# A change to a kernel

A Trainium2 kernel in Tile. Each change is traced through the code before it is run; then its result is given, and at the end why.

## The inputs

The reference program's inputs, by name, type and shape:

~~~text
x: float32 [8, 512, 256]
ctx_768: float32 [8, 64, 192]
mask_BxS2_bk0: bool [8, 64]
mask_BxS_bf1: bool [8, 512]
mask_BxS2_bf1: bool [8, 64]
L0_xattn_W_q: float32 [256, 512]
L0_xattn_W_k: float32 [192, 512]
L0_xattn_W_v: float32 [192, 512]
L0_xattn_W_o: float32 [512, 256]
L0_xattn_b_o: float32 [256]
L0_ffn_expert_sel: float32 [16, 256]
L0_ffn_keys: float32 [16, 256, 64]
L0_ffn_values: float32 [16, 64, 256]
L0_ffn_route_scale: float32 [1]
L1_xattn_Wq: float32 [256, 128]
L1_xattn_Wk: float32 [192, 128]
L1_xattn_Wv: float32 [192, 256]
L1_xattn_W_film_in: float32 [256, 512]
L1_xattn_b_film_in: float32 [512]
L1_xattn_W_film_out: float32 [256, 512]
L1_xattn_b_film_out: float32 [512]
L1_xattn_g_norm_in: float32 [256]
L1_xattn_b_norm_in: float32 [256]
L1_xattn_g_norm_out: float32 [256]
L1_xattn_b_norm_out: float32 [256]
L1_xattn_g_ffn: float32 [256]
L1_xattn_b_ffn: float32 [256]
L1_xattn_W1: float32 [256, 1024]
L1_xattn_b1: float32 [1024]
L1_xattn_W2: float32 [1024, 256]
L1_xattn_b2: float32 [256]
L1_xattn_log_dt: float32 [256]
L1_xattn_A_re: float32 [256, 64]
L1_xattn_A_im: float32 [256, 64]
L1_xattn_C_re: float32 [256, 64]
L1_xattn_C_im: float32 [256, 64]
L1_xattn_D_skip: float32 [256]
L1_xattn_mod_gate: float32 []
L1_ffn_gate_w: float32 [8, 256]
L1_ffn_ln_gamma: float32 [256]
L1_ffn_ln_beta: float32 [256]
L1_ffn_fc1s: float32 [8, 1024, 256]
L1_ffn_b1s: float32 [8, 1024]
L1_ffn_fc2s: float32 [8, 256, 1024]
L1_ffn_b2s: float32 [8, 256]
~~~

## The kernel

This version passes the check below. Parts that the changes do not touch are left out, as marked.

~~~python
import math
from types import SimpleNamespace
from contextlib import ExitStack
import concourse.bass as bass
import concourse.tile as tile
from concourse import mybir
from concourse._compat import with_exitstack
from concourse.masks import make_identity
F32 = mybir.dt.float32
I32 = mybir.dt.int32
U8 = mybir.dt.uint8
F16 = mybir.dt.float16
# ... lines 13 to 15 left out
AX = mybir.AxisListType
PSUM = bass.MemoryType.PSUM
DRAM = bass.MemoryType.DRAM
P = 128
B, S, D = 8, 512, 256
NT = B * S
TPB = S // P
NTILE = NT // P
SC, DC = 64, 192
H0, H1 = 8, 4
NE0, NE1 = 16, 8
FF = 1024
NF = FF // P
# ... lines 29 to 31 left out
CAP = NT // NE1
NQ = CAP // P
ROW = D + NE1
# ... lines 35 to 39 left out
IN_TIME = (0, 1, 3, 2)
SEARCH_ROUNDS = 13
BUILD_STEPS = 159
ROUND = 12582912.0
INV2PI = 1.0 / (2.0 * math.pi)
PI_A = 6.28125
PI_B = 2.0 * math.pi - PI_A
SIN_MAX = 3.1415925
LN2_A = 0.693359375
LN2_B = math.log(2.0) - LN2_A
@with_exitstack
def xattn_ffn_two_layers(ctx: ExitStack, tc: tile.TileContext, a: dict, out: bass.AP):
    nc = tc.nc
# ... lines 53 to 67 stand in the diff
        t = p.tile(shape, dtype, name=name)
        (eng or nc.sync).dma_start(t, src)
        return t
    def spread_row(p, name, src, eng=None):
        return load(p, name, src.partition_broadcast(P), [P, src.shape[0]], F32, eng)
    def bcast(ap, shape):
        return ap.to_broadcast(shape)
    def tiles(b):
        return slice(b * TPB, (b + 1) * TPB)
    xr = a["x"].rearrange("(t p) d -> p t d", p=P)
    outr = out.rearrange("(t p) d -> p t d", p=P)
    mid_x = dram.tile([NT, D], F32, name="mid_x")
    midr = mid_x.rearrange("(t p) d -> p t d", p=P)
    tab = dram.tile([NT, ROW], F32, name="tab")
    tabr = tab.rearrange("(t p) d -> p t d", p=P)
    ident = const.tile([P, P], F32, name="ident")
    make_identity(nc, ident)
    ident_h = const.tile([P, P], BF16, name="ident_h")
    nc.vector.tensor_copy(ident_h, ident)
    mhalf = const.tile([P, 1], F32, name="mhalf")
    nc.gpsimd.memset(mhalf, -0.5)
    Kf = const.tile([P, 12, D], F32, name="Kf")
    scores = const.tile([P, NTILE, NE1], F32, name="scores")
    def key_bias(p, src, name):
        m8 = p.tile([P, B * SC], U8, name=name + "_u8")
        nc.scalar.dma_start(m8, src.partition_broadcast(P))
        mb = p.tile([P, B * SC], F32, name=name)
        nc.vector.tensor_scalar(mb, m8, 1.0, FMAX, ALU.subtract, ALU.mult)
        return mb
    def inv_sqrt(dst, var):
# ... lines 98 to 107 stand in the diff
            nc.vector.bn_stats(st, src)
            nc.vector.bn_aggr(self.mv[:, t, :], st)
# ... lines 110 to 118 stand in the diff
                nc.gpsimd.tensor_tensor(r2, r2, self.mv[:, sl, 1], ALU.mult)
                inv_sqrt(r2, r2)
        def apply(self, dst, src, t):
# ... lines 122 to 146 stand in the diff
            due += [(t0 + (t1 - t0) * (k + 0.5) / n, i) for k in range(n)]
        for _, i in sorted(due):
            next(parts[i][0], None)
        for p in parts:
            assert next(p[0], "done") == "done", p
    def two_layers(first, rhs):
        acc = [ps_o() for _ in range(TPB // 2)]
        for f in range(NF):
            h = first(f)
            yield
# ... lines 157 to 162 left out
                    stop=(f == NF - 1 and j % 2 == 1),
                )
            yield
        return [v.rearrange("p (i d) -> p i d", i=2) for v in acc]
    eb = pool(ctx, "early_b")
    kblk = eb.tile([P, B, H1, SC], F32, name="kblk")
    nc.gpsimd.memset(kblk, 0.0)
    V1T = eb.tile([P, 2, B * SC], F32, name="V1T")
    sr, sl = ExitStack(), ExitStack()
    fw = pool(sr, "f0_c", side="right")
# ... lines 173 to 182 stand in the diff
    with ExitStack() as s0:
        wp = pool(s0, "a0_w")
        ctxT = load(wp, "ctxT", a["ctxT"].rearrange("(c p) s -> p c s", c=2), [96, 2, B * SC], eng=nc.scalar)
        wk = load(wp, "wk", a["Wk0"].rearrange("(c p) n -> p c n", c=2), [96, 2, 512], eng=nc.scalar)
        wqT = load(wp, "wqT", a["WqT0"].rearrange("(c p) n -> p c n", p=P), [P, 4, D], eng=nc.scalar)
        wv = load(wp, "wv", a["Wv0"].rearrange("(c p) n -> p c n", c=2), [96, 2, 512])
# ... lines 189 to 195 stand in the diff
        keys = load(fw, "keys", a["keys"].rearrange("(k p) n -> p k n", p=P), [P, 2, FF])
        vals = load(fw, "vals", a["vals"].rearrange("(c p) n -> p c n", p=P), [P, NF, D])
        selT = load(fw, "selT", a["selT"].rearrange("(k p) n -> p k n", p=P), [P, 2, NE0])
# ... lines 199 to 204 stand in the diff
                mm(ps, [(w[:, c, m * P : (m + 1) * P], ctxT[:, c, :]) for c in range(2)])
                nc.scalar.copy(dst[:, m, :], ps)
        for h in range(H0):
            r0 = 64 * (h % 2)
            for dq in range(2):
                ps = ps_m()
                mm(ps, [(wqT[r0 : r0 + 64, h // 2, dq * P : (dq + 1) * P], kT[r0 : r0 + 64, h // 2, :])])
                nc.vector.tensor_copy(M0[:, dq, :, h, :], ps.rearrange("p (b j) -> p b j", b=B))
        for b in range(B):
            for hp in range(2):
                ps = ps_m()
                for g in range(2):
                    for r0 in (0, 64):
                        c = 2 * hp + g
                        mm(
                            ps[r0 : r0 + 64, g * D : (g + 1) * D],
                            [(vT[r0 : r0 + 64, c, b * SC : (b + 1) * SC], wo[r0 : r0 + 64, c, :])],
                        )
                nc.vector.tensor_copy(VO[:, b, 2 * hp : 2 * hp + 2, :], ps.rearrange("p (g d) -> p g d", g=2))
        ps = ps_m()
        mm(ps, [(wk1[:, c, :], ctxT[:, c, :]) for c in range(2)])
        for h in range(H1):
            r = slice(32 * h, 32 * h + 32)
            nc.scalar.copy(kblk[r, :, h, :], ps[r].rearrange("p (b j) -> p b j", b=B))
        for m in range(2):
# ... lines 230 to 235 stand in the diff
        nc.gpsimd.iota(sp_i, [[1, NE0], [0, 64]], base=3 * NE0, channel_multiplier=-1)
        nc.vector.tensor_scalar(sp_i, sp_i, NE0 - 1, None, ALU.bitwise_and)
        nc.vector.tensor_scalar(spread.rearrange("p f n -> p (f n)"), sp_i, 0.0, None, ALU.is_equal)
    def conv_kernel(stack):
        kg = pool(stack, "kg")
        shp = [P, D]
        dskip = kg.tile([1, D], F32, name="dskip")
        Kt = kg.tile([P, TPB, D], F32, name="Kt")
        jv = kg.tile([P, 32], F32, name="jv")
        hv = kg.tile([P, 16], F32, name="hv")
# ... lines 246 to 256 left out
        def reduced(k, w):
            ts(k, w, INV2PI, ROUND, ALU.mult, ALU.add)
            yield
            ts(k, k, ROUND, None, ALU.subtract)
# ... lines 261 to 266 left out
        def params():
# ... lines 268 to 270 left out
            nc.gpsimd.memset(ph[0:64], math.pi / 2)
# ... lines 272 to 274 left out
            kts.append(pool(stack, "kt"))
        def params_in(kp):
# ... lines 277 to 283 left out
            ts(k, ldt, 1.0 / math.log(2.0), ROUND, ALU.mult, ALU.add)
            ts(k, k, ROUND, None, ALU.subtract)
# ... lines 286 to 300 left out
            nc.scalar.activation(em1, av, AF.Tanh, scale=0.5)
# ... lines 302 to 319 left out
            tt(er, er, q, ALU.subtract)
# ... lines 321 to 325 left out
            tt(nr, nr, t1, ALU.subtract)
# ... lines 327 to 343 left out
            tt(dci, dci, t1, ALU.subtract)
# ... lines 345 to 351 left out
        def u_part(c):
# ... lines 353 to 355 left out
            dsl = slice(d0, d0 + n)
            def per_d(v):
                return bcast(v[:, dsl].unsqueeze(2), shape)
            hb = bcast(hv.unsqueeze(1), shape)
# ... lines 360 to 383 left out
        def v_part(c):
# ... lines 385 to 387 left out
            dsl = slice(d0, d0 + n)
            def per_d(v):
                return bcast(v[:, dsl].unsqueeze(2), shape)
            jb = bcast(jv.unsqueeze(1), shape)
# ... lines 392 to 405 left out
            ps = ps_m()
            for d in range(n):
                mm(ps[0:32, d * 16 : (d + 1) * 16], [(e[:, d, :], U[:, (d0 + d) % (D // 2), :])])
# ... lines 409 to 411 left out
        def transform():
            FW = []
            for j, name in enumerate(("k_e", "k_w", "k_c", "k_k")):
                FW.append(kts[0].tile([P, 1024], F32, name=name))
                nc.sync.dma_start(FW[-1], a["FW"].rearrange("(j p) k -> p j k", p=P)[:, j, :])
            tt(Kt[0:1, 0, :], Kt[0:1, 0, :], dskip, ALU.add)
            for f in range(8):
                ps = ps_m()
                mm(ps[:, :D], [(FW[j][:, f * P : (f + 1) * P], Kt[:, j, :]) for j in range(TPB)])
                nc.scalar.copy(Kf[:, f, :], ps[:, :D])
                yield
            nc.vector.tensor_copy(Kf[:, 8:12, :], Kf[:, 0:4, :])
            nc.vector.tensor_copy(Kf[0:1, 8, :], Kf[0:1, 4, :])
            nc.vector.memset(Kf[0:1, 4, :], 0.0)
        yield from params()
        for half in range(2):
            for c in (2 * half, 2 * half + 1):
                yield from u_part(c)
            for c in range(4 * half, 4 * half + 4):
                yield from v_part(c)
# ... lines 432 to 455 stand in the diff
            sc = a0t.tile([P, H0, SC], F32, name="sc", bufs=4)
# ... lines 457 to 463 stand in the diff
            )
            mx = small.tile([P, H0], F32, name="mx0")
            nc.vector.tensor_reduce(mx, sc, AX.X, ALU.max)
            nc.vector.tensor_tensor(sc, sc, bcast(mx.unsqueeze(2), [P, H0, SC]), ALU.subtract)
            nc.scalar.activation(sc, sc, AF.Exp)
            sm = small.tile([P, H0], F32, name="sm0")
            nc.vector.tensor_reduce(sm, sc, AX.X, ALU.add)
            nc.vector.reciprocal(sm, sm)
# ... lines 472 to 484 stand in the diff
        scs = {}
        for j in range(TPB + 2):
            if j < TPB:
                scs[j] = weights(j)
                yield
            if j > 1:
                values(j - 2, scs.pop(j - 2))
                yield
        n_f0.close(b)
# ... lines 494 to 515 stand in the diff
        wrk = f0t.tile([P, TPB, NP], F32, name="wrk")
        for j in range(TPB):
            nc.vector.max(m8[:, j, :], lg[:, j, :])
        nc.vector.memset(m8[:, :, KTOP0:8], PAD)
        for j in range(TPB):
            nc.vector.match_replace(wrk[:, j, :], m8[:, j, :], lg[:, j, :], 2.0 * PAD)
        sel = f0t.tile([P, TPB, NE0], F32, name="sel")
        nc.vector.tensor_tensor(sel, wrk[:, :, 0:NE0], lg[:, :, 0:NE0], ALU.not_equal)
        nc.vector.tensor_tensor(w, w, sel, ALU.mult)
        sm = small.tile([P, TPB], F32, name="sm1")
# ... lines 526 to 554 stand in the diff
            nc.vector.tensor_tensor(h, h, wB, ALU.mult)
            return h
        for i, acc in enumerate((yield from two_layers(first, vals))):
            pair = xb[:, 2 * i : 2 * i + 2, :]
            nc.vector.tensor_tensor(pair, acc, pair, ALU.add)
            for j in (2 * i, 2 * i + 1):
                n_a1.rows(xb[:, j, :], b * TPB + j)
        n_a1.close(b)
        nc.sync.dma_start(midr[:, tiles(b), :], xb)
    build = conv_kernel(sl)
# ... lines 565 to 570 stand in the diff
        sl.close()
        ns.xb_p = pool(sx, "xb", 4)
# ... lines 573 to 578 stand in the diff
        ns.tm = a1c.tile([P, NTILE], F32, name="tm")
        nc.vector.tensor_scalar(ns.tm, tm8, 1.0 / H1, None, ALU.mult)
        with ExitStack() as st:
            tmp = pool(st, "a1_w")
            gb = [spread_row(tmp, n, a[n]) for n in ("g_in", "b_in")]
            ns.films = {
                "in": film_weights(tmp, "W_fi", "b_fi", "Fin", gb),
                "out": film_weights(tmp, "W_fo", "b_fo", "Fout"),
            }
        ns.FX = load(a1c, "FX", a["FX"].rearrange("(j p) k -> p j k", p=P), [P, 2, 1024])
        ns.a1t = pool(s2l, "a1_t", 2)
        ns.cvt = pool(s2l, "cv_t", 2)
    def dense():
        sr.close()
        late = pool(s2r, "late", side="right")
        ns.IW = load(late, "IW", a["IW"].rearrange("(f p) t -> p f t", p=P), [P, 8, 2 * P])
        ns.w1 = load(late, "w1", a["W1"].rearrange("(k p) n -> p k n", p=P), [P, 2, FF])
        ns.w2 = load(late, "w2", a["W2"].rearrange("(c p) n -> p c n", p=P), [P, NF, D])
        ns.gff = load(late, "gff", a["g_ffn"], [P, 2])
        ns.bff = load(late, "bff", a["b_ffn"], [P, 2])
        ns.b1 = load(late, "b1", a["b1"], [P, NF])
        ns.b2 = spread_row(late, "b2", a["b2"])
# ... lines 601 to 606 stand in the diff
        w = load(ns.a1c, name + "_w", a[wname].rearrange("(k p) n -> p k n", p=P), [P, 2, 2 * D])
        brow = ns.a1c.tile([65, 2 * D], F32, name=name + "_b")
        nc.sync.dma_start(brow[64:65, :], a[bname].rearrange("(o d) -> o d", o=1))
        nc.vector.tensor_scalar(brow[64:65, :], brow[64:65, :], ns.gate[64:65, :], None, ALU.mult)
        nc.vector.tensor_scalar(brow[64:65, :D], brow[64:65, :D], 1.0, None, ALU.add)
        nc.vector.tensor_scalar(w, w, ns.gate, None, ALU.mult)
        if gb is not None:
            for rows, v in ((slice(0, P), w), (slice(64, 65), brow[64:65].unsqueeze(1))):
                n = rows.stop - rows.start
                s, h = v[:, :, :D], v[:, :, D:]
                g, b_ = (bcast(t[rows].unsqueeze(1), [n, v.shape[1], D]) for t in gb)
                t = tmp.tile([P, 2, D], F32, name=name + "_t")[rows, : v.shape[1]]
                nc.vector.tensor_tensor(t, s, b_, ALU.mult)
                nc.vector.tensor_tensor(h, h, t, ALU.add)
                nc.vector.tensor_tensor(s, s, g, ALU.mult)
# ... lines 622 to 628 stand in the diff
        nc.gpsimd.tensor_copy(F[64:65, :], brow[64:65, :])
        return F
    xbs, xis, ams = {}, {}, {}
    def attend1(b):
# ... lines 633 to 643 stand in the diff
        yield
# ... lines 645 to 651 stand in the diff
            )
            sc = ns.a1t.tile([P, H1, SC], F32, name="sc1", bufs=5)
# ... lines 654 to 660 stand in the diff
            )
            scs.append(sc)
        yield
        for j in range(TPB):
            t = b * TPB + j
            sc = scs[j]
            wrk = ns.a1t.tile([P, H1, SC], F32, name="wrk1", bufs=3)
            top = ns.a1t.tile([P, H1, KTOP1], F32, name="top", bufs=3)
            sm = small.tile([P, H1], F32, name="sm2")
            nmx = small.tile([P, H1], F32, name="nmx")
# ... lines 671 to 679 left out
            nc.vector.tensor_tensor(wrk, wrk, sc, ALU.not_equal)
            for h in range(H1):
                nc.scalar.activation(
                    top[:, h, :], top[:, h, :], AF.Exp, bias=nmx[:, h : h + 1], accum_out=sm[:, h : h + 1]
                )
                nc.scalar.activation(sc[:, h, :], sc[:, h, :], AF.Exp, bias=nmx[:, h : h + 1])
            nc.vector.reciprocal(sm, sm)
            nc.vector.tensor_scalar(sm, sm, ns.tm[:, t : t + 1], None, ALU.mult)
            nc.gpsimd.tensor_tensor(wrk, wrk, bcast(sm.unsqueeze(2), [P, H1, SC]), ALU.mult)
            nc.gpsimd.tensor_tensor(sc, sc, wrk, ALU.mult)
# ... lines 690 to 696 stand in the diff
        nc.scalar.copy(amT[0:SC, :], pa[0:SC, :])
# ... lines 698 to 706 stand in the diff
    KfX = Kf[:, 4:12, :].rearrange("p (c f) d -> p f c d", c=2)
    def convolve(b):
        xb, xi, amT = xbs[b], xis[b], ams.pop(b)
        Fout = film("out", b)
        fold = [ns.cvt.tile([P, 2, D], F32, name="fold%d" % i, bufs=1) for i in range(2)]
        nc.vector.tensor_tensor(fold[0], xi[:, 0:2, :], xi[:, 2:4, :], ALU.add)
        nc.gpsimd.tensor_tensor(fold[1], xi[:, 0:2, :], xi[:, 2:4, :], ALU.subtract)
# ... lines 714 to 720 stand in the diff
                    [
                        (ns.FX[:, h, (4 * c + f) * P : (4 * c + f + 1) * P], fold[(c + f // 2) % 2][:, h, :])
                        for h in range(2)
                    ],
                )
            xf = ps.rearrange("p (c d) -> p c d", c=2)
            for o, (kk, op) in enumerate(((Kf8, ALU.subtract), (KfX, ALU.add))):
                t = ns.cvt.tile([P, 2, D], F32, name="t%d" % o)
                nc.vector.tensor_tensor(t, xf, kk[:, f], ALU.mult)
                y = ns.cvt.tile([P, D], F32, name="yf", bufs=10)
                nc.gpsimd.tensor_tensor(y, t[:, 0, :], t[:, 1, :], op)
# ... lines 732 to 738 stand in the diff
            even = ns.cvt.tile([P, D], F32, name="even")
            nc.scalar.copy(even, ps[:, :D])
            for j, op in ((h, ALU.add), (h + 2, ALU.subtract)):
                t = b * TPB + j
                yv = ns.cvt.tile([P, D], F32, name="yv")
# ... lines 744 to 750 stand in the diff
                nc.gpsimd.tensor_tensor(xi[:, j, :], yv, u, ALU.add)
                n_f1.rows(xi[:, j, :], t)
                yield
# ... lines 754 to 770 stand in the diff
            return g
        for i, acc in enumerate((yield from two_layers(first, ns.w2))):
            pair = xi[:, 2 * i : 2 * i + 2, :]
            nc.vector.tensor_tensor(pair, acc, pair, ALU.add)
            for j in (2 * i, 2 * i + 1):
                n_out.rows(xi[:, j, :], b * TPB + j)
        n_out.close(b)
    def settle(b):
        xb, xi = xbs[b], xis[b]
        for j in range(TPB):
            t = b * TPB + j
            r = ns.zt_p.tile([P, D], F32, name="r_out", bufs=2)
            n_out.apply(r, xi[:, j, :], t)
            nc.gpsimd.tensor_tensor(r, r, ns.gout, ALU.mult)
            nc.gpsimd.tensor_tensor(r, r, ns.bout, ALU.add)
            nc.vector.tensor_tensor(xb[:, j, :], xb[:, j, :], r, ALU.add)
            n_z.rows(xb[:, j, :], t)
            yield
        n_z.close(b)
# ... lines 790 to 814 stand in the diff
        for i, j in enumerate(IN_TIME[2:]):
            nc.gpsimd.tensor_copy(zt[:, j, D:], scores[:, b * TPB + 2 + i, :])
        nc.sync.dma_start(tabr[:, sl, :], zt)
    def once(action):
        action()
        yield
    T2 = 8.0
# ... lines 822 to 833 stand in the diff
        parts += [
            (attend1(b), 20, t + 0.05, t + 1),
            (convolve(b), 12, t + 1.2, t + 2.2),
            (dense1(b), 18, t + 2.25, t + 3.25),
            (settle(b), 5, t + 3.3, t + 3.45),
            (offer(b), 2, t + 3.7, t + 3.9),
        ]
    parts.append((once(s2l.close), 1, T2 + B + 1.25, T2 + B + 1.25))
    emit(parts)
    s2r.close()
    sx.close()
    last = pool(ctx, "last")
    gam = load(last, "gam", a["gamma"], [P, 2])
    bet = load(last, "bet", a["beta"], [P, 2])
    bb1 = load(last, "bb1", a["b1s"], [P, NE1 * NF])
    bb2 = last.tile([P, NE1, D], F32, name="bb2")
# ... lines 850 to 852 left out
    tok = last.tile([P, NTILE], F32, name="tok")
    tok4 = tok.rearrange("p (b i) -> p b i", i=TPB)
    for i, j in enumerate(IN_TIME):
        nc.gpsimd.iota(
            tok4[:, :, i],
            [[S, B]],
# ... lines 859 to 876 left out
    nc.vector.tensor_scalar(same_i, same_i, NE1 - 1, None, ALU.bitwise_and)
# ... lines 878 to 881 left out
    step = last.tile([P, SEARCH_ROUNDS, 3], F32, name="step")
    for r in range(SEARCH_ROUNDS):
        nc.vector.tensor_scalar(step[:, r, :], third, 2.0 ** (-1 - 2 * r), None, ALU.mult)
    wpool = pool(ctx, "fc_w", 2)
    def fc_weights(e):
        f1 = wpool.tile([P, 2, FF], F32, name="fc1")
        nc.sync.dma_start(f1, a["fc1T"][e].rearrange("(k p) n -> p k n", p=P))
        f2 = wpool.tile([P, NF, D], F32, name="fc2")
        nc.sync.dma_start(f2, a["fc2T"][e].rearrange("(c p) n -> p c n", p=P))
        return f1, f2
# ... lines 892 to 898 stand in the diff
    thr = last.tile([P, 1], F32, name="thr")
    nc.vector.memset(thr, 0.0)
    for r in range(SEARCH_ROUNDS):
        cand = small.tile([P, 3], F32, name="cand")
        nc.vector.tensor_scalar(cand, step[:, r, :], thr, None, ALU.add)
        cnt = small.tile([P, 3], F32, name="cnt")
        for i in range(3):
            ge = small.tile([P, 2 * P], F16, name="ge")
            nc.vector.tensor_scalar(
                ge, sT, cand[:, i : i + 1], None, ALU.is_ge, ALU.add, accum_out=cnt[:, i : i + 1]
            )
        cnt_h = small.tile([P, 3], F16, name="cnt_h")
        nc.vector.tensor_copy(cnt_h, cnt)
        pso = ps_o()
        mm(pso[:, :3], [(same, cnt_h)])
        ok = small.tile([P, 3], F32, name="ok")
        taken = small.tile([P, 1], F32, name="taken")
        nc.vector.tensor_scalar(ok, pso[:, :3], CAP - 0.5, None, ALU.is_ge, ALU.add, accum_out=taken)
# ... lines 917 to 923 stand in the diff
    slot = last.tile(shp, F16, name="slot")
    tokq = last.tile([P, NE1, NTILE, NQ], F16, name="tokq")
    with ExitStack() as s7:
        sp = pool(s7, "sel_p")
        cat = sp.tile([P, 2, NE1, NTILE], F16, name="cat")
        tb = sp.tile([P, NE1], F32, name="tb")
        nc.vector.tensor_copy(tb, pst[:, :NE1])
        tbb = bcast(tb.unsqueeze(2), shp)
        nc.vector.tensor_tensor(cat[:, 0], by_e, tbb, ALU.is_gt)
        nc.vector.tensor_tensor(cat[:, 1], by_e, tbb, ALU.is_equal)
        catf = cat.rearrange("p g e t -> p (g e t)")
        total = ps_m()
        mm(total, [(ones_h, catf)])
        within = ps_m()
        cat4 = catf.rearrange("p (n i) -> p n i", i=TPB)
        within4 = within.rearrange("p (n i) -> p n i", i=TPB)
        mm(within4[:, :, 0:2], [(behind, cat4[:, :, 0:2])])
        mm(within4[:, :, 2:4], [(behind_m, cat4[:, :, 2:4])])
        seg = sp.tile([P, 2 * NE1, NTILE], F32, name="seg")
        nc.gpsimd.memset(seg, 1.0)
        nc.gpsimd.memset(seg[:, :, 0:1], 0.0)
        run = sp.tile([P, 2, NE1, NTILE], F32, name="run")
# ... lines 946 to 949 left out
        pos2 = sp.tile([P, 2, NE1, NTILE], F32, name="pos2")
        pos2f = pos2.rearrange("p g e t -> p (g e t)")
        nc.vector.tensor_tensor(pos2f, runf, within, ALU.add)
        nc.vector.tensor_tensor(
            pos2[:, 1], pos2[:, 1], bcast(run[:, 0, :, NTILE - 1 : NTILE], shp), ALU.add
        )
        nc.vector.scalar_tensor_tensor(pos2f, pos2f, OUT_OF_LIST, catf, ALU.subtract, ALU.mult)
        pos = sp.tile(shp, I32, name="pos")
        nc.vector.scalar_tensor_tensor(pos, pos2[:, 0], OUT_OF_LIST, pos2[:, 1], ALU.add, ALU.add)
        part = sp.tile([P, 2, NE1, NTILE], I32, name="part")
# ... lines 960 to 962 left out
        tkb = bcast(tok.unsqueeze(1), shp)
# ... lines 964 to 967 left out
    wk2 = pool(ctx, "x_t", 2)
    yp = pool(ctx, "x_y", 3 * NQ)
    def listed(e):
        hot = wk2.tile([P, NTILE, P], F16, name="hot")
        nc.vector.tensor_tensor(
            hot,
            bcast(iota_a.unsqueeze(1), [P, NTILE, P]),
            bcast(slot[:, e, :].unsqueeze(2), [P, NTILE, P]),
# ... lines 976 to 978 left out
        mm(pso[:, :NQ], [(hot[:, t, :], tokq[:, e, t, :]) for t in range(NTILE)])
        idx = wk2.tile([P, NQ], I32, name="idx", bufs=3)
        nc.vector.tensor_scalar(idx, pso[:, :NQ], TOK_SHIFT, None, ALU.add)
        ys = []
        for q in range(NQ):
# ... lines 984 to 987 left out
                in_=tab[:, :],
                in_offset=bass.IndirectOffsetOnAxis(ap=idx[:, q : q + 1], axis=0),
            )
            ys.append(y)
        return idx, ys
    lists = {0: listed(0)}
    for e in range(NE1):
        f1, f2 = fcs.pop(e)
        if e + 1 < NE1:
            lists[e + 1] = listed(e + 1)
# ... lines 998 to 1004 stand in the diff
            mm(ps, [(f1[:, k, f * P : (f + 1) * P], yT[:, k, :]) for k in range(2)])
            c = e * NF + f
            nc.scalar.activation(gT[:, f, :], ps, AF.Gelu_apprx_tanh, bias=bb1[:, c : c + 1])
        for q in range(NQ):
            pso = ps_o()
            mm(pso[:, :D], [(gT[:, f, q * P : (q + 1) * P], f2[:, f, :]) for f in range(NF)])
            o = wk2.tile([P, D], F32, name="o", bufs=2 * NQ)
            nc.vector.tensor_tensor(o, pso[:, :D], bb2[:, e, :], ALU.add)
            nc.vector.tensor_scalar(o, o, ys[q][:, D + e : D + e + 1], None, ALU.mult)
            nc.gpsimd.indirect_dma_start(
# ... lines 1015 to 1020 left out
        if e + 2 < NE1:
            fcs[e + 2] = fc_weights(e + 2)
def _places():
    import numpy as np
    p = np.arange(P)
    return np.concatenate([p, P + p, S - 1 - p, S - P - 1 - p])
def _dft():
    import numpy as np
    n = 2 * S
    t = np.arange(S, dtype=np.float64)[:, None]
    k = np.concatenate([np.arange(0, S, 2), np.arange(1, S, 2)])
    ki = k.copy()
    ki[0] = S
# ... lines 1034 to 1036 left out
    fw[:, S] = np.where(np.arange(S) % 2 == 0, 1.0, -1.0)
    h = 2.0 * np.arange(S // 2, dtype=np.float64)[:, None] + 1.0
# ... lines 1039 to 1041 left out
    w = np.full(2 * S, 2.0 / n)
    w[0] = w[S] = 1.0 / n
    iw = fx.T * w[:, None]
    return [np.ascontiguousarray(v.astype(np.float32)) for v in (fw, fx, iw)]
def _layout(i):
    import numpy as np
    i = {k: np.asarray(v) for k, v in i.items()}
    def c(v):
        return np.ascontiguousarray(v)
    def cols(v):
        return c(v.reshape(-1, P).T)
    def twice(v):
        return c(np.concatenate([v.T, v.T], axis=0))
    fw, fx, iw = _dft()
# ... lines 1056 to 1061 stand in the diff
        "tmask": cols(i["mask_BxS_bf1"][:, place]),
        "WqT0": c(i["L0_xattn_W_q"].T),
        "Wk0": c(i["L0_xattn_W_k"]),
        "Wv0": c(i["L0_xattn_W_v"]),
        "Wo0": c(i["L0_xattn_W_o"]),
        "b_o": c(i["L0_xattn_b_o"]),
        "selT": c(i["L0_ffn_expert_sel"].T),
        "keys": c(i["L0_ffn_keys"].transpose(1, 0, 2).reshape(D, FF)),
        "vals": c(i["L0_ffn_values"].reshape(FF, D)),
        "route_scale": c(i["L0_ffn_route_scale"]),
        "Wq1": c(i["L1_xattn_Wq"]),
# ... lines 1073 to 1082 left out
        "g_ffn": cols(i["L1_xattn_g_ffn"]),
        "b_ffn": cols(i["L1_xattn_b_ffn"]),
        "W1": c(i["L1_xattn_W1"]),
        "b1": cols(i["L1_xattn_b1"]),
# ... lines 1087 to 1089 left out
        "A_re": twice(i["L1_xattn_A_re"]),
        "A_im": twice(i["L1_xattn_A_im"]),
        "C_re": twice(i["L1_xattn_C_re"]),
        "C_im": twice(i["L1_xattn_C_im"]),
        "D_skip": c(i["L1_xattn_D_skip"]),
        "mod_gate": c(i["L1_xattn_mod_gate"].reshape(1)),
        "gwT": c(i["L1_ffn_gate_w"].T),
        "gamma": cols(i["L1_ffn_ln_gamma"]),
        "beta": cols(i["L1_ffn_ln_beta"]),
        "fc1T": c(i["L1_ffn_fc1s"].transpose(0, 2, 1)),
        "b1s": cols(i["L1_ffn_b1s"]),
        "fc2T": c(i["L1_ffn_fc2s"].transpose(0, 2, 1)),
        "b2s": c(i["L1_ffn_b2s"].reshape(-1)),
# ... lines 1103 to 1106 left out
def kernel(**inputs):
# ... lines 1108 to 1115 left out
    out = nc.dram_tensor("out_0", (NT, D), F32, kind="ExternalOutput").ap()
# ... lines 1117 to 1119 left out
    y = r.results[0]["out_0"].reshape(B, S, D)
    back = y.copy()
    back[:, _places(), :] = y
    return back
~~~

## The check

Each version is built for the chip and then run in the instruction-level simulator with its race detector on. The run must end, and the outputs must be finite and agree with the reference within bounds. A version can fail by a data race, a semaphore race, a deadlock, NaN or inf, wrong values, a read of memory that it has not written, or a refusal by the build. The simulator fills memory that was never written with NaN and refuses most reads of bytes that still belong to an earlier tile. Tile gives a tile its slot at its first write; tiles of one tag take their slots in the order in which the code first writes them, while other ready work may be reordered; a deadlock over slots is found when the kernel is built. The race detector takes semaphore waits and drains, with what follows from them, as order. Queue order serves between TensorE's matmuls and transposes, except in the row-tile case below; on another engine it does not order a compute instruction's write after an earlier compute instruction's read, whatever the distance. It also counts as data races, when nothing orders them, two engines on one PSUM bank and 32-partition quadrant, reads included; two matmuls from different row tiles of one tiling mode into one bank and quadrant; and two Pool instructions in which different Q7 cores both read or both write the same 16 partitions, the cores being counted from each operand's start partition. A wait on an engine's compute instruction covers its earlier compute instructions. Most reads of SBUF or PSUM bytes last written under another tensor's name are refused, padding included.

## Change 1, to the kernel above

~~~diff
--- before.py
+++ after.py
@@ -53,15 +53,19 @@
     def pool(stack, name, bufs=1, **kw):
         return stack.enter_context(tc.tile_pool(name=name, bufs=bufs, **kw))
     const = pool(ctx, "const")
-    pt = pool(ctx, "pt", 2, space=PSUM)
-    pm = pool(ctx, "pm", 4, space=PSUM)
+    pt = [pool(ctx, "pt%d" % i, 1, space=PSUM) for i in range(2)]
+    pm = [pool(ctx, "pm%d" % i, 2, space=PSUM) for i in range(2)]
     po = pool(ctx, "po", 2, space=PSUM)
     small = pool(ctx, "small", 4)
     dram = pool(ctx, "dram", 1, space=DRAM)
-    def ps_t():
-        return pt.tile([P, 512], F32, name="ps_t")
-    def ps_m():
-        return pm.tile([P, 512], F32, name="ps_m")
+    turn = [0]
+    def ps_t(i):
+        return pt[i].tile([P, 512], F32, name="ps_t")
+    def ps_m(i=None):
+        if i is None:
+            turn[0] += 1
+            i = turn[0] % 2
+        return pm[i].tile([P, 512], F32, name="ps_m")
     def ps_o():
         return po.tile([P, 512], F32, name="ps_o")
     def load(p, name, src, shape, dtype=F32, eng=None):
@@ -98,10 +102,10 @@
         nc.gpsimd.tensor_scalar(dst, var, EPS, None, ALU.add)
         nc.gpsimd.tensor_tensor(dst, dst, bcast(mhalf, dst.shape), ALU.pow)
     class Norm:
-        def __init__(self, name, twice=False):
+        def __init__(self, name, twice=False, scale_only=False):
             self.mv = const.tile([P, NTILE, 2], F32, name="mv_" + name)
             self.rs = const.tile([P, NTILE], F32, name="rs_" + name)
-            self.nm = const.tile([P, NTILE], F32, name="nm_" + name)
+            self.nm = None if scale_only else const.tile([P, NTILE], F32, name="nm_" + name)
             self.r2 = const.tile([P, NTILE], F32, name="r2_" + name) if twice else None
         def rows(self, src, t):
             st = small.tile([P, 6], F32, name="bnst")
@@ -110,9 +114,10 @@
         def close(self, b):
             sl = tiles(b)
             inv_sqrt(self.rs[:, sl], self.mv[:, sl, 1])
-            nc.vector.scalar_tensor_tensor(
-                self.nm[:, sl], self.mv[:, sl, 0], -1.0, self.rs[:, sl], ALU.mult, ALU.mult
-            )
+            if self.nm is not None:
+                nc.vector.scalar_tensor_tensor(
+                    self.nm[:, sl], self.mv[:, sl, 0], -1.0, self.rs[:, sl], ALU.mult, ALU.mult
+                )
             if self.r2 is not None:
                 r2 = self.r2[:, sl]
                 nc.gpsimd.tensor_tensor(r2, self.rs[:, sl], self.rs[:, sl], ALU.mult)
@@ -122,25 +127,37 @@
             nc.scalar.activation(
                 dst, src, AF.Identity, bias=self.nm[:, t : t + 1], scale=self.rs[:, t : t + 1]
             )
-    n_a0, n_f0, n_f1, n_out = Norm("a0"), Norm("f0"), Norm("f1"), Norm("out")
+    n_a0, n_f0 = Norm("a0", scale_only=True), Norm("f0", scale_only=True)
+    n_f1, n_out = Norm("f1"), Norm("out")
     n_a1, n_z = Norm("a1", True), Norm("z", True)
-    def transposed(p, rows, name, evict=None):
-        pts = [ps_t() for _ in range(D // P)]
-        for j in range(TPB):
-            r = rows(j)
-            for k in range(D // P):
-                nc.tensor.transpose(pts[k][:, j * P : (j + 1) * P], r[:, k * P : (k + 1) * P], ident)
-        dst = p.tile([P, D // P, S], F32, name=name)
+    def transposed(i, p, rows, name, evict=None, **kw):
+        dst = p.tile([P, D // P, S], F32, name=name, **kw)
         for k in range(D // P):
+            ps = ps_t((i + k) % 2 if i > 1 else i)
+            for j, r in enumerate(rows):
+                nc.tensor.transpose(ps[:, j * P : (j + 1) * P], r[:, k * P : (k + 1) * P], ident)
             if evict is None:
-                nc.scalar.copy(dst[:, k, :], pts[k])
+                nc.scalar.copy(dst[:, k, :], ps)
             else:
-                evict(dst[:, k, :], pts[k], k)
+                evict(dst[:, k, :], ps, k)
         return dst
     def mm(ps, pairs):
         n = len(pairs)
         for i, (lhsT, rhs) in enumerate(pairs):
             nc.tensor.matmul(ps, lhsT, rhs, start=(i == 0), stop=(i == n - 1))
+    center = [const.tile([P, P], F32, name="center%d" % i) for i in range(2)]
+    nc.vector.tensor_scalar(center[0], ident, 1.0 / D, None, ALU.subtract)
+    nc.gpsimd.memset(center[1], -1.0 / D)
+    def centered(w, n):
+        for c in range(0, n, 512):
+            cols = slice(c, min(c + 512, n))
+            pss = []
+            for m in range(2):
+                ps = ps_m()[:, : cols.stop - c]
+                mm(ps, [(center[(k + m) % 2], w[:, k, cols]) for k in range(2)])
+                pss.append(ps)
+            for m in range(2):
+                nc.vector.tensor_copy(w[:, m, cols], pss[m])
     def emit(parts):
         due = []
         for i, (g, n, t0, t1) in enumerate(parts):
@@ -173,10 +190,15 @@
     xa = pool(sr, "xa", 3, side="right")
     f0t = pool(sr, "f0_t", 2, side="right")
     xs = {}
+    xt = pool(sl, "xt", 2)
+    xts = {}
+    xTr = a["xT"].rearrange("(k p) t -> p k t", p=P)
     def load_x(b):
         xs[b] = xa.tile([P, TPB, D], F32, name="xa")
         nc.sync.dma_start(xs[b], xr[:, tiles(b), :])
-    load_x(0)
+    def load_xT(b):
+        xts[b] = xt.tile([P, 2, S], F32, name="xT")
+        nc.sync.dma_start(xts[b], xTr[:, :, b * S : (b + 1) * S])
     cw = pool(sl, "a0_c")
     M0 = cw.tile([P, 2, B, H0, SC], F32, name="M0")
     VO = cw.tile([P, B, H0 // 2, D], F32, name="VO")
@@ -189,7 +211,9 @@
         wo = load(wp, "wo", a["Wo0"].rearrange("(c p) n -> p c n", p=P), [P, 4, D])
         mb0 = key_bias(cw, a["mask0"], "mb0")
         bo = spread_row(cw, "bo", a["b_o"], nc.scalar)
-        load_x(1)
+        for b in range(2):
+            load_xT(b)
+            load_x(b)
         load_x(2)
         wk1 = load(wp, "wk1", a["Wk1"].rearrange("(c p) n -> p c n", c=2), [96, 2, P])
         wv1 = load(wp, "wv1", a["Wv1"].rearrange("(c p) n -> p c n", c=2), [96, 2, D])
@@ -199,6 +223,13 @@
         rsc = spread_row(fw, "rsc", a["route_scale"])
         kT = wp.tile([P, 4, B * SC], F32, name="kT")
         vT = wp.tile([P, 4, B * SC], F32, name="vT")
+        sq = wp.tile([P, 4], F32, name="sq")
+        nc.vector.tensor_reduce(sq, wqT, AX.X, ALU.add)
+        nc.vector.tensor_scalar(sq, sq, 0.125 / D, None, ALU.mult)
+        for c in range(4):
+            nc.vector.tensor_scalar(
+                wqT[:, c, :], wqT[:, c, :], 0.125, sq[:, c : c + 1], ALU.mult, ALU.subtract
+            )
         for w, dst in ((wk, kT), (wv, vT)):
             for m in range(4):
                 ps = ps_m()
@@ -230,6 +261,8 @@
             ps = ps_m()
             mm(ps, [(wv1[:, c, m * P : (m + 1) * P], ctxT[:, c, :]) for c in range(2)])
             nc.scalar.copy(V1T[:, m, :], ps)
+    centered(keys, FF)
+    centered(selT, NE0)
     spread = fw.tile([3 * NE0, NF, P], BF16, name="spread")
     with ExitStack() as st:
         sp_i = pool(st, "f0_i").tile([3 * NE0, FF], I32, name="sp_i")
@@ -432,24 +465,18 @@
         yield from transform()
     a0t = pool(sl, "a0_t", 2)
     def attend0(b):
-        xb = xs[b]
+        xb, xT = xs[b], xts.pop(b)
         for j in range(TPB):
             n_a0.rows(xb[:, j, :], b * TPB + j)
+            nc.gpsimd.tensor_tensor(xb[:, j, :], xb[:, j, :], bo, ALU.add)
         n_a0.close(b)
-        def rows(j):
-            xn = a0t.tile([P, D], F32, name="xn")
-            n_a0.apply(xn, xb[:, j, :], b * TPB + j)
-            nc.gpsimd.tensor_tensor(xb[:, j, :], xb[:, j, :], bo, ALU.add)
-            return xn
-        yield
-        xnT = transposed(a0t, rows, "xnT")
         yield
         def weights(j):
-            ps = ps_m()
+            ps = ps_m(0)
             mm(
                 ps,
                 [
-                    (xnT[:, k, j * P : (j + 1) * P], M0[:, k, b, :, :].rearrange("p h j -> p (h j)"))
+                    (xT[:, k, j * P : (j + 1) * P], M0[:, k, b, :, :].rearrange("p h j -> p (h j)"))
                     for k in range(2)
                 ],
             )
@@ -457,7 +484,7 @@
             nc.vector.scalar_tensor_tensor(
                 sc,
                 ps.rearrange("p (h j) -> p h j", h=H0),
-                0.125,
+                n_a0.rs[:, b * TPB + j : b * TPB + j + 1],
                 bcast(mb0[:, b * SC : (b + 1) * SC].unsqueeze(1), [P, H0, SC]),
                 ALU.mult,
                 ALU.add,
@@ -472,13 +499,13 @@
             nc.gpsimd.tensor_tensor(sc, sc, bcast(sm.unsqueeze(2), [P, H0, SC]), ALU.mult)
             return sc
         def values(j, sc):
-            pe = ps_t()
+            pe = ps_t(0)
             scf = sc.rearrange("p h j -> p (h j)")
             for q in range(4):
                 nc.tensor.transpose(pe[:, q * P : (q + 1) * P], scf[:, q * P : (q + 1) * P], ident)
             eT = a0t.tile([P, 4, P], F32, name="eT")
             nc.scalar.copy(eT.rearrange("p q t -> p (q t)"), pe)
-            ps = ps_m()
+            ps = ps_m(0)
             mm(ps[:, :D], [(eT[:, q, :], VO[:, b, q, :]) for q in range(4)])
             nc.vector.tensor_tensor(xb[:, j, :], ps[:, :D], xb[:, j, :], ALU.add)
             n_f0.rows(xb[:, j, :], b * TPB + j)
@@ -494,22 +521,24 @@
     routed = {}
     def route0(b):
         xb = xs[b]
-        def rows(j):
-            xn = f0t.tile([P, D], F32, name="xn")
-            n_f0.apply(xn, xb[:, j, :], b * TPB + j)
-            return xn
-        xnT = transposed(f0t, rows, "xnT")
+        xT = transposed(1, f0t, [xb[:, j, :] for j in range(TPB)], "xT0")
         yield
-        psr = ps_m()
+        psr = ps_m(1)
         for j in range(TPB):
             mm(
                 psr[:, j * NE0 : (j + 1) * NE0],
-                [(xnT[:, k, j * P : (j + 1) * P], selT[:, k, :]) for k in range(2)],
+                [(xT[:, k, j * P : (j + 1) * P], selT[:, k, :]) for k in range(2)],
             )
         NP = NE0 + 8 - KTOP0
         lg = f0t.tile([P, TPB, NP], F32, name="lg")
         nc.gpsimd.memset(lg[:, :, NE0:NP], PAD)
-        nc.vector.tensor_copy(lg[:, :, 0:NE0], psr[:, : TPB * NE0].rearrange("p (j e) -> p j e", j=TPB))
+        rs = n_f0.rs[:, tiles(b)]
+        nc.vector.tensor_tensor(
+            lg[:, :, 0:NE0],
+            psr[:, : TPB * NE0].rearrange("p (j e) -> p j e", j=TPB),
+            bcast(rs.unsqueeze(2), [P, TPB, NE0]),
+            ALU.mult,
+        )
         w = f0t.tile([P, TPB, NE0], F32, name="w")
         nc.scalar.activation(w, lg[:, :, 0:NE0], AF.Sigmoid)
         m8 = f0t.tile([P, TPB, 8], F32, name="m8")
@@ -526,29 +555,29 @@
         nc.vector.tensor_reduce(sm, w, AX.X, ALU.add)
         nc.vector.tensor_scalar(sm, sm, 1e-9, None, ALU.max)
         nc.vector.reciprocal(sm, sm)
+        nc.vector.scalar_tensor_tensor(sm, sm, rsc, rs, ALU.mult, ALU.mult)
         nc.vector.tensor_tensor(w, w, bcast(sm.unsqueeze(2), [P, TPB, NE0]), ALU.mult)
-        nc.vector.tensor_scalar(w, w, rsc, None, ALU.mult)
         w3 = f0t.tile([P, TPB, 3, NE0], BF16, name="w3")
         for i in range(3):
             nc.vector.tensor_copy(w3[:, :, i, :], w)
             if i < 2:
                 nc.vector.tensor_tensor(w, w, w3[:, :, i, :], ALU.subtract)
         yield
-        pw = pt.tile([P, 1024], BF16, name="ps_t")
+        pw = pt[1].tile([P, 1024], BF16, name="ps_t")
         for j in range(TPB):
             nc.tensor.transpose(
                 pw[: 3 * NE0, j * P : (j + 1) * P], w3[:, j].rearrange("p i e -> p (i e)"), ident_h
             )
         wT = f0t.tile([3 * NE0, S], BF16, name="wT")
         nc.scalar.copy(wT, pw[: 3 * NE0, :S])
-        routed[b] = xnT, wT
+        routed[b] = xT, wT
     def experts0(b):
         xb = xs[b]
-        xnT, wT = routed.pop(b)
+        xT, wT = routed.pop(b)
         def first(f):
-            ps = ps_m()
-            mm(ps, [(keys[:, k, f * P : (f + 1) * P], xnT[:, k, :]) for k in range(2)])
-            wB = ps_m()
+            ps = ps_m(1)
+            mm(ps, [(keys[:, k, f * P : (f + 1) * P], xT[:, k, :]) for k in range(2)])
+            wB = ps_m(1)
             mm(wB, [(spread[:, f, :], wT)])
             h = f0t.tile([P, S], F32, name="hT", bufs=3)
             nc.scalar.activation(h, ps, AF.Relu)
@@ -565,6 +594,9 @@
     def staged(b):
         load_x(b)
         yield
+    def staged_T(b):
+        load_xT(b)
+        yield
     ns = SimpleNamespace()
     s2l, s2r, sx = ExitStack(), ExitStack(), ExitStack()
     def convolving():
@@ -573,6 +605,8 @@
         ns.xi_p = pool(sx, "xi", 4)
         a1c = ns.a1c = pool(s2l, "a1_c")
         ns.wq1 = load(a1c, "wq1", a["Wq1"].rearrange("(k p) n -> p k n", p=P), [P, 2, P])
+        centered(ns.wq1, P)
+        nc.vector.tensor_scalar(ns.wq1, ns.wq1, 1.0 / math.sqrt(32.0), None, ALU.mult)
         gate = ns.gate = spread_row(a1c, "gate", a["mod_gate"])
         ns.mb1 = key_bias(a1c, a["mask2"], "mb1")
         tm8 = load(a1c, "tm8", a["tmask"], [P, NTILE], U8)
@@ -601,6 +635,7 @@
         ns.gout = spread_row(late, "gout", a["g_out"])
         ns.bout = spread_row(late, "bout", a["b_out"])
         ns.gwT = load(late, "gwT", a["gwT"].rearrange("(k p) n -> p k n", p=P), [P, 2, NE1])
+        centered(ns.gwT, NE1)
         ns.f1t = pool(s2r, "f1_t", 2, side="right")
         ns.zt_p = pool(s2r, "z_t", side="right")
     def film_weights(tmp, wname, bname, name, gb=None):
@@ -622,7 +657,7 @@
         return w, brow
     def film(which, b):
         w, brow = ns.films[which]
-        ps = ps_m()
+        ps = ps_m(0)
         mm(ps[0:SC, :], [(V1T[:, k, b * SC : (b + 1) * SC], w[:, k, :]) for k in range(2)])
         F = ns.a1t.tile([65, 2 * D], F32, name="F" + which, bufs=1)
         nc.scalar.copy(F[0:SC, :], ps[0:SC, :])
@@ -633,11 +668,8 @@
         xb = xbs[b] = ns.xb_p.tile([P, TPB, D], F32, name="xb")
         nc.sync.dma_start(xb, midr[:, tiles(b), :])
         xi = xis[b] = ns.xi_p.tile([P, TPB, D], F32, name="xi")
-        def rows(j):
-            n_a1.apply(xi[:, j, :], xb[:, j, :], b * TPB + j)
-            return xi[:, j, :]
-        uT = transposed(ns.a1t, rows, "uT")
-        psq = ps_m()
+        uT = transposed(0, ns.a1t, [xb[:, j, :] for j in range(TPB)], "uT", bufs=1)
+        psq = ps_m(0)
         mm(psq, [(ns.wq1[:, k, :], uT[:, k, :]) for k in range(2)])
         qT = ns.a1t.tile([P, S], F32, name="qT")
         nc.scalar.copy(qT, psq)
@@ -645,7 +677,7 @@
         am = ns.a1t.tile([P, TPB, SC], F32, name="am")
         scs = []
         for j in range(TPB):
-            ps = ps_m()
+            ps = ps_m(0)
             mm(
                 ps[:, : H1 * SC],
                 [(qT[:, j * P : (j + 1) * P], kblk[:, b].rearrange("p h j -> p (h j)"))],
@@ -654,7 +686,7 @@
             nc.vector.scalar_tensor_tensor(
                 sc,
                 ps[:, : H1 * SC].rearrange("p (h j) -> p h j", h=H1),
-                1.0 / math.sqrt(32.0),
+                n_a1.rs[:, b * TPB + j : b * TPB + j + 1],
                 bcast(ns.mb1[:, b * SC : (b + 1) * SC].unsqueeze(1), [P, H1, SC]),
                 ALU.mult,
                 ALU.add,
@@ -690,7 +722,7 @@
             nc.vector.tensor_reduce(am[:, j, :], sc.rearrange("p h j -> p j h"), AX.X, ALU.add)
         yield
         Fin = film("in", b)
-        pa = ps_t()
+        pa = ps_t(0)
         for j in range(TPB):
             nc.tensor.transpose(pa[0:SC, j * P : (j + 1) * P], am[:, j, :], ident)
         amT = ams[b] = ns.a1t.tile([65, S], F32, name="amT")
@@ -698,9 +730,10 @@
         nc.gpsimd.memset(amT[64:65, :], 1.0)
         for j in range(TPB):
             t = b * TPB + j
-            ps = ps_m()
+            ps = ps_m(0)
             mm(ps, [(amT[:, j * P : (j + 1) * P], Fin)])
             v = xi[:, j, :]
+            n_a1.apply(v, xb[:, j, :], t)
             nc.vector.scalar_tensor_tensor(v, v, n_a1.r2[:, t : t + 1], ps[:, :D], ALU.mult, ALU.mult)
             nc.vector.tensor_tensor(v, v, ps[:, D:], ALU.add)
     Kf8 = Kf[:, 0:8, :].rearrange("p (c f) d -> p f c d", c=2)
@@ -714,7 +747,7 @@
         yield
         yf = [None] * 8
         for f in range(4):
-            ps = ps_m()
+            ps = ps_m(0)
             for c in range(2):
                 mm(
                     ps[:, c * D : (c + 1) * D],
@@ -732,7 +765,7 @@
                 yf[4 * o + f] = y
             yield
         for h in range(2):
-            ps = ps_m()
+            ps = ps_m(0)
             for i, part in enumerate(((0, 1, 6, 7), (4, 5, 2, 3))):
                 mm(ps[:, i * D : (i + 1) * D], [(ns.IW[:, f, h * P : (h + 1) * P], yf[f]) for f in part])
             yield
@@ -744,7 +777,7 @@
                 nc.vector.tensor_tensor(yv, even, ps[:, D:], op)
                 u = ns.cvt.tile([P, D], F32, name="u")
                 n_a1.apply(u, xb[:, j, :], t)
-                psf = ps_m()
+                psf = ps_m(0)
                 mm(psf, [(amT[:, j * P : (j + 1) * P], Fout)])
                 nc.vector.tensor_tensor(yv, yv, psf[:, :D], ALU.mult)
                 nc.vector.tensor_tensor(yv, yv, psf[:, D:], ALU.add)
@@ -754,17 +787,16 @@
         n_f1.close(b)
     def dense1(b):
         xi = xis[b]
-        def rows(j):
-            hn = ns.f1t.tile([P, D], F32, name="hn")
-            n_f1.apply(hn, xi[:, j, :], b * TPB + j)
+        hn = ns.f1t.tile([P, TPB, D], F32, name="hn", bufs=1)
+        for j in range(TPB):
+            n_f1.apply(hn[:, j, :], xi[:, j, :], b * TPB + j)
             nc.gpsimd.tensor_tensor(xi[:, j, :], xi[:, j, :], ns.b2, ALU.add)
-            return hn
         def affine(dst, src, k):
             nc.scalar.activation(dst, src, AF.Identity, bias=ns.bff[:, k : k + 1], scale=ns.gff[:, k : k + 1])
-        hT = transposed(ns.f1t, rows, "hT1", affine)
+        hT = transposed(1, ns.f1t, [hn[:, j, :] for j in range(TPB)], "hT1", affine)
         yield
         def first(f):
-            ps = ps_m()
+            ps = ps_m(1)
             mm(ps, [(ns.w1[:, k, f * P : (f + 1) * P], hT[:, k, :]) for k in range(2)])
             g = ns.f1t.tile([P, S], F32, name="gT", bufs=4)
             nc.scalar.activation(g, ps, AF.Gelu, bias=ns.b1[:, f : f + 1])
@@ -790,25 +822,35 @@
         z = zs[b] = ns.zt_p.tile([P, TPB, D], F32, name="z")
         for j in range(TPB):
             n_z.apply(z[:, j, :], xb[:, j, :], b * TPB + j)
-            nc.gpsimd.tensor_tensor(xb[:, j, :], xb[:, j, :], z[:, j, :], ALU.add)
     zs = {}
     def offer(b):
         xis.pop(b)
         xb, z = xbs.pop(b), zs.pop(b)
-        zT = transposed(ns.zt_p, lambda j: z[:, j, :], "zT")
+        zT = transposed(1, ns.zt_p, [xb[:, j, :] for j in range(TPB)], "zT")
         yield
+        for j in range(TPB):
+            nc.gpsimd.tensor_tensor(xb[:, j, :], xb[:, j, :], z[:, j, :], ALU.add)
         zt = ns.zt_p.tile([P, TPB, ROW], F32, name="zt")
         for j in range(TPB):
             t = b * TPB + j
             nc.scalar.activation(zt[:, j, :D], z[:, j, :], AF.Identity, scale=n_z.r2[:, t : t + 1])
-        ps = ps_m()
-        for i, j in enumerate(IN_TIME):
+        ps = ps_m(1)
+        for j in range(TPB):
             mm(
-                ps[:, i * NE1 : (i + 1) * NE1],
+                ps[:, j * NE1 : (j + 1) * NE1],
                 [(zT[:, k, j * P : (j + 1) * P], ns.gwT[:, k, :]) for k in range(2)],
             )
         sl = tiles(b)
-        nc.scalar.activation(scores[:, sl, :], ps[:, : TPB * NE1].rearrange("p (j e) -> p j e", j=TPB), AF.Tanh)
+        lg = small.tile([P, TPB, NE1], F32, name="lg1")
+        nc.vector.tensor_tensor(
+            lg,
+            ps[:, : TPB * NE1].rearrange("p (j e) -> p j e", j=TPB),
+            bcast(n_z.rs[:, sl].unsqueeze(2), [P, TPB, NE1]),
+            ALU.mult,
+        )
+        for i, j in ((0, 0), (2, 3), (3, 2)):
+            n = 2 if i == 0 else 1
+            nc.scalar.activation(scores[:, b * TPB + i : b * TPB + i + n, :], lg[:, j : j + n, :], AF.Tanh)
         nc.vector.tensor_scalar(scores[:, sl, :], scores[:, sl, :], 1.0, 0.5, ALU.add, ALU.mult)
         nc.sync.dma_start(outr[:, sl, :], xb)
         nc.gpsimd.tensor_copy(zt[:, 0:2, D:], scores[:, b * TPB : b * TPB + 2, :])
@@ -822,12 +864,14 @@
     parts = [(build, BUILD_STEPS, 1.2, 7.8)]
     for b in range(B):
         parts += [
-            (attend0(b), 11, b, b + 1),
+            (attend0(b), 10, b, b + 1),
             (route0(b), 3, b + 1.05, b + 1.35),
             (experts0(b), 17, b + 1.5, b + 2.4),
         ]
         if b >= 3:
-            parts.append((staged(b), 2, b - 0.55, b - 0.45))
+            parts.append((staged(b), 1, b - 0.5, b - 0.5))
+        if b >= 2:
+            parts.append((staged_T(b), 1, b - 0.6, b - 0.6))
     parts += [(once(convolving), 1, T2, T2), (once(dense), 1, B + 1.45, B + 1.45)]
     for b in range(B):
         t = T2 + b
@@ -892,7 +936,7 @@
     fcs = {e: fc_weights(e) for e in range(2)}
     scores_f = scores.rearrange("p t e -> p (t e)")
     sT = last.tile([P, 2 * P], F32, name="sT")
-    pst = ps_t()
+    pst = ps_t(0)
     for h in range(2):
         nc.tensor.transpose(pst[:, h * P : (h + 1) * P], scores_f[:, h * P : (h + 1) * P], ident)
     nc.vector.tensor_copy(sT, pst[:, : 2 * P])
@@ -917,7 +961,7 @@
         nc.vector.scalar_tensor_tensor(thr, taken, 2.0 ** (-1 - 2 * r), thr, ALU.mult, ALU.add)
     thr_w = last.tile([P, P], F32, name="thr_w")
     nc.vector.tensor_copy(thr_w, bcast(thr, [P, P]))
-    pst = ps_t()
+    pst = ps_t(1)
     nc.tensor.transpose(pst[:, :P], thr_w, ident)
     by_e = scores.rearrange("p t e -> p e t")
     shp = [P, NE1, NTILE]
@@ -998,7 +1042,7 @@
         idx, ys = lists.pop(e)
         def affine(dst, src, k):
             nc.scalar.activation(dst, src, AF.Identity, bias=bet[:, k : k + 1], scale=gam[:, k : k + 1])
-        yT = transposed(wk2, lambda q, ys=ys: ys[q], "yT", affine)
+        yT = transposed(2, wk2, ys, "yT", affine)
         gT = wk2.tile([P, NF, CAP], F32, name="gT2")
         for f in range(NF):
             ps = ps_m()
@@ -1056,6 +1100,7 @@
     place = _places()
     return {
         "x": c(i["x"][:, place, :].reshape(NT, D)),
+        "xT": c(i["x"][:, place, :].reshape(NT, D).T),
         "ctxT": c(i["ctx_768"].reshape(B * SC, DC).T),
         "mask0": c(i["mask_BxS2_bk0"].reshape(-1)),
         "mask2": c(i["mask_BxS2_bf1"].reshape(-1)),
~~~

### Trace

1. Inventory, in diff order.
 - PSUM: `pt` becomes `pt0`, `pt1` (1 bank each); `pm` becomes `pm0`, `pm1` (2 each); `po` keeps 2. `ps_m()` without an index alternates.
 - `Norm(scale_only=True)` drops `nm` for a0 and f0.
 - `transposed` takes an index and a list, and evicts chunk by chunk.
 - `center` (2 x 512 B) and `centered` are new.
 - `xt` pool (2 x 4 KiB) and `load_xT` are new.
 - `wqT` is centred and scaled; `keys`, `selT`, `wq1`, `gwT` are centred.
 - `attend0` uses `xT`; `route0`, `experts0`, `attend1`, `offer` use raw rows with `rs` applied later.
 - `hn` becomes one [P, 4, 256] tile; `uT` gets `bufs=1`; `xb + z` moves into `offer`; `lg1` is new.
 - Step counts, `staged_T` and host `xT` change.

2. PSUM space: 1+1+2+2+2 = 8 banks of 2 KiB, exactly the eight that exist. `pw` is [P, 1024] BF16 = 2 KiB, one bank, tag `ps_t` in `pt[1]`. It fits.

3. `centered` algebra. Output chunk m is the sum over k of `center[(k + m) % 2]` transposed times `w[:, k]`. For m=0: k=0 gets I-1/256, k=1 gets -1/256. For m=1: k=0 gets -1/256, k=1 gets I-1/256. Both matrices are symmetric, so this is w minus its column mean over 256 rows. For `keys`, columns 0..512 then 512..1024; for `selT` 16; `wq1` 128; `gwT` 8. Does writing w in place spoil the second product? Both `mm` calls precede both `tensor_copy(w[:, m, cols], pss[m])` in code, and Tile tracks the write-after-read. The two `ps` come from different pools because `turn` alternates. Sound.

4. `wqT`: `sq` = 0.125/256 times the row sum, [P, 4]; then 0.125*w - sq, per row over D. That is the centred weight with the old 0.125 folded in. The instruction mixes an immediate with a [P, 1] pointer. The Trainium skill says, on DVE scalar operands, that an immediate is fp32 whatever the dtype of the other scalar, so the two kinds combine. `sq` is written in full before it is read.

5. `attend0` values: `M0` holds D chunk dq on partitions; `xTr` is "(k p) t", the same split. Score = rs * (x . M0c) + mask, equal to the old normalised product, since the mean term vanishes in M0c. Column order: host `xT` is the transpose of the same `x[:, place]` array, so columns b*512.. match. `n_a0.rows` reads `xb`, then Pool adds `bo`; the old code also added `bo` before `values`. Does anything still use `nm` of a0 or f0? Both `apply` calls on them are removed in the diff, and `close` guards with `if self.nm is not None`.

6. Steps and slots. `attend0` yields once, then j=0..5: four for weights, four for values, so 9 yields and a tenth `next` ends it; count 10 agrees. `staged` with n=1 loads on its one `next`, then the assert finishes it. `xT` slots: xT0 and xT1 load up front; xT2 at 1.4, after attend0(0) ended at 0.95; xT7 at 6.4, after attend0(5) ended at 5.95. `xts[2]` exists before attend0(2) starts at 2.05. `xa` slot for b=3 at 2.5 follows experts0(0), whose last step is at about 2.37. `convolving` at 8.0 closes `sl` after attend0(7) at 7.95 and the build at 7.8.

7. Can two-slot pools deadlock? In `first` of `experts0`, `ps` is freed by the Relu, which needs nothing of `wB`; so one free slot suffices. `weights`, `values`, `film` and `psq` use each tile and drain it before a yield. In `convolve`, `ps` of the IW product lives across yields while `psf` needs a second slot of `pm0`. Attend1 tiles in between take that second slot and release it without waiting on `convolve`. The next `convolve` starts only after this one (t+1.2 to t+2.2 each), so only one tile is held across yields. `v_part`'s drain is left out in lines 409 to 411; a tile there takes one slot of either pool, which still leaves one.

8. `ps_t` with one buffer: `transposed` writes four transposes, evicts, then takes k=1. The old form needed two live tiles; this one needs one at a time. `pe`, `pa`, `pw` are drained in the same step. In the expert loop i=2 gives `ps_t(0)` then `ps_t(1)`; `pst` from `ps_t(1)` is released after the copy to `tb`.

9. `route0`: lg = rs * (x . selTc) matches the old logits. Relu(rs*u) = rs*Relu(u) as rs > 0, and `sm` picks up `rsc` and `rs`, [P, 4] each with `rsc` [P, 1]. The first-layer product uses the unnormalised `xT`, so one factor rs is due, and one is given. `xT0` has 2 buffers; route0(b+1) at b+2.05 overlaps experts0(b) to b+2.4, exactly two.

10. `attend1`: `uT` comes from raw `xb`; scores are rs * (q . k), with 1/sqrt(32) in `wq1`. Is `xi` read before it is written? The first access is now `n_a1.apply(v, xb[:, j, :], t)`, then the multiply by `r2`; `convolve` reads `xi` later. All four j are written.

11. `dense1`: all four `hn` rows are written before the k loop reads them. ACT reads `xi` before Pool adds `b2`, a tracked pair.

12. `offer`: transposes read `xb` before Pool adds `z`, so logits use the pre-sum rows that `n_z` measured. Tanh slots: scores 0,1 from j 0,1; 2 from 3; 3 from 2, which is `IN_TIME`. `lg` combines one PSUM input with SBUF, legal on VectorE.

13. Space. While `wp` is open, in bytes: `cw` about 69,100, `wp` 40,000, f0t 19,700, fw 18,600, xa 12,288, eb 12,288, xt 8,192, const 18,200, small about 4,000: about 202,400 of some 212,900. Later `a0t` lost 10 KiB and f0t 2 KiB against 9.5 KiB gained; then `uT` saves 4 KiB against 2 KiB for `hn` and 1.5 KiB in const and small. The build's `kg` is partly left out, but the net change there is negative.

14. Weighing. No fault is found. The riskiest new access is `convolve`'s `ps` held over yields in the two-slot `pm0`; it closes because `psf` and every attend1 tile drain without needing the held one to be released. What remains is rounding near a top-k cut: raw rows against centred weights change only low bits. The forecast is that the version passes.

Verdict before the run: it passes the check (chance of passing: 82 in 100).

### Result

The version passed the check.

## Why change 1 passed

A near version read memory that it had not written, or went out of bounds:

~~~text
RuntimeError: Attempt to read data for sbuf tensor rs_f0_94 (id: 14) accessed memory that's uninitialized
~~~

From that version to this one:

~~~diff
--- before.py
+++ after.py
@@ -865,5 +865,5 @@
     for b in range(B):
         parts += [
-            (attend0(b), 9, b, b + 1),
+            (attend0(b), 10, b, b + 1),
             (route0(b), 3, b + 1.05, b + 1.35),
             (experts0(b), 17, b + 1.5, b + 2.4),
~~~

The fragile place is the step count of `attend0`. As changed, it yields once after `n_a0.close(b)`, then four times after `weights` and four after `values`: 9 yields. `n_f0.close(b)` stands after the last, so only a tenth `next` traces it. `(attend0(b), 10, b, b + 1)` places that call at b + 0.95; the first call of `route0(b)` comes at b + 1.10, so `rs_f0` is written in code before it is read. Before the change there were 10 yields and a count of 11; one yield went, so 10 is right.

The near version had 9. Its nine scheduled calls stop at the ninth yield. The tenth comes from `assert next(p[0], "done") == "done", p`, after every scheduled step of every part. The generator then ends, so the assert is satisfied, but `n_f0.close(b)` is traced after `route0(b)`. Tile orders conflicting accesses as the code issues them; it does not make an earlier read wait for a later write. The message names `rs_f0_94` as uninitialized; the reader is likely the multiply by `bcast(rs.unsqueeze(2), [P, TPB, NE0])`, which the message does not name. The rule comes from `emit`: n yields need a count of n + 1 if code after the last yield must run on time.

The trace in hindsight. The forecast was right. Step 6 decided it: it counted 9 yields, a tenth `next`, and the last call at 0.95. It did not say what stands behind that tenth call, `n_f0.close(b)`, nor that the assert in `emit` would let a count of 9 build. Steps 7 and 13 rested partly on left-out lines: the drain in `v_part`, the value of `KTOP0`, and tiles of `kg`. The pass settles, for this build and simulator run, the doubts about slots, space and rounding near a top-k cut; a run on a chip is not run.

To carry over. When a change removes a yield from a generator stepped by a fixed count, recount the yields and check that the code after the last one is still traced before the parts that read its results; here an assert at the end silently ran the late code and did not catch a count one too low.
